# A change to a kernel

A Trainium2 kernel in Tile for eight cores. Each change is traced through the code before it is run; then its result is given, and at the end why.

## The inputs

From the reference program:

~~~python
kernel_name = 'mk_cond_seq_d2_seqx_r4_2e5cb8'
~~~

The reference program's inputs, by name, type and shape, before any split over the cores:

~~~text
x: bfloat16 [2, 1024, 256]
cond_2048: bfloat16 [2, 512]
mask_BxS_ff1: bfloat16 [2, 1024]
mask_BxSx1_fk1: bfloat16 [2, 1024, 1]
L0_cond_norm_w: bfloat16 [256]
L0_cond_norm_b: bfloat16 [256]
L0_cond_q_w: bfloat16 [256, 256]
L0_cond_q_b: bfloat16 [256]
L0_cond_k_w: bfloat16 [256, 256]
L0_cond_k_b: bfloat16 [256]
L0_cond_v_w: bfloat16 [256, 256]
L0_cond_v_b: bfloat16 [256]
L0_cond_emb_w: bfloat16 [512, 512]
L0_cond_emb_b: bfloat16 [512]
L0_cond_sb_norm_w: bfloat16 [256]
L0_cond_sb_norm_b: bfloat16 [256]
L0_cond_out_w: bfloat16 [256, 256]
L0_cond_out_b: bfloat16 [256]
L1_cond_ln_w: bfloat16 [256]
L1_cond_ln_b: bfloat16 [256]
L1_cond_Wq: bfloat16 [256, 256]
L1_cond_bq: bfloat16 [256]
L1_cond_Wk: bfloat16 [256, 256]
L1_cond_bk: bfloat16 [256]
L1_cond_Wv: bfloat16 [256, 256]
L1_cond_bv: bfloat16 [256]
L1_cond_W_emb: bfloat16 [512, 512]
L1_cond_b_emb: bfloat16 [512]
L1_cond_ln2_w: bfloat16 [256]
L1_cond_ln2_b: bfloat16 [256]
L1_cond_W_out: bfloat16 [256, 256]
L1_cond_b_out: bfloat16 [256]
~~~

## The kernel

This version passes the check below.

~~~python
import math
from contextlib import ExitStack
import ml_dtypes
import numpy as np
from concourse import bass, mybir
from concourse.masks import make_identity
from concourse.kernels.custom_comms.operand import DstId, remote_transfer
from concourse.libnrt import PhysicalAddress, get_dma_mask_from_physical, logical_to_physical_core_id
AF = mybir.ActivationFunctionType
OP = mybir.AluOpType
AX = mybir.AxisListType
ET = mybir.EngineType
F32 = mybir.dt.float32
I32 = mybir.dt.int32
BF = mybir.dt.bfloat16
EPS = 1e-5
SHIFT = 24.0
GROUPS = [list(range(8))]
def input_shard_spec():
    return {
        "x": ("core_a", ("core_b", "hbm"), None),
        "cond_2048": ("core_a", None),
        "mask_BxS_ff1": ("core_a", None),
        "mask_BxSx1_fk1": ("core_a", None, None),
    }
def chip_of(arm):
    rank = arm.logical % 8
    phys = lambda r: logical_to_physical_core_id(arm.logical - rank + r, arm.node_id_4, trn_type="TRN2")
    assert phys(rank) == int(arm) % 128 and all(phys(r) // 8 == phys(rank) // 8 for r in range(8))
    return rank, phys(rank), phys
def run(*gens):
    res = [None] * len(gens)
    live = list(range(len(gens)))
    while live:
        for i in list(live):
            try:
                next(gens[i])
            except StopIteration as e:
                res[i] = e.value
                live.remove(i)
    return res
def stagger(first, second, extras, warm):
    order = [(0, 1), (1, 1), (0, 1), (2, 1), (0, 1), (2, 1), (0, 1), (3, 1), (2, 1), (1, 1), (0, 1), (1, 2), (2, 1), (0, 2), (2, 1), (1, 1), (0, 1), (1, 3)]
    gens = [first, second]
    for i, n in order:
        for _ in range(n):
            extras.pop(0)() if i == 2 else warm() if i == 3 else next(gens[i])
    return run(first, second)
def kernel(tc, ins, outs):
    nc = tc.nc
    x, out = ins["x"], outs[0]
    ctab = np.zeros((128, 8), np.float32)
    for p in range(128):
        ctab[p, (p // 16) % 4] = 1.0
        ctab[p, 4 + p // 32] = 1.0
    const_dram = nc.inline_tensor(ctab.astype(ml_dtypes.bfloat16), name="ctab")
    with (
        tc.sbuf_pool(name="w", bufs=1) as wp,
        tc.sbuf_pool(name="a", bufs=2) as ap,
        tc.psum_pool(name="pss", bufs=2) as pss,
        tc.psum_pool(name="psa", bufs=2) as psa,
        tc.psum_pool(name="psm", bufs=2) as psm,
        tc.manual_schedule(engines={ET.PE, ET.Activation, ET.DVE, ET.SP, ET.Pool}),
    ):
        def bank(name, dt=F32):
            return psm.tile([128, 512] if dt == F32 else [128, 1024], dt, name=name, tag="m")
        def abank(name, dt=F32):
            return psa.tile([128, 512] if dt == F32 else [128, 1024], dt, name=name, tag="acc")
        def sbank(name, dt=F32):
            return pss.tile([128, 1024] if dt == F32 else [128, 2048], dt, name=name, tag="s")
        wq = wp.tile([128, 2, 256], BF, name="wq")
        wk = wp.tile([128, 2, 256], BF, name="wk")
        wv = wp.tile([128, 2, 256], BF, name="wv")
        ct = wp.tile([128, 8], BF, name="ct")
        pcv = lambda w: w.rearrange("(c p) n -> p c n", p=128)
        par, ind = ct[:, 0:4], ct[:, 4:8]
        identity = wp.tile([128, 128], BF, name="identity")
        make_identity(nc, identity[:])
        ident = identity[:]
        xq = wp.tile([128, 2, 256], BF, name="xq")
        nc.sync.dma_start(out=xq[:], in_=x[0].rearrange("(t p) d -> p t d", p=128))
        nc.scalar.dma_start(out=wk[:], in_=pcv(ins["L0_cond_k_w"][:, :]))
        rows1 = wp.tile([4, 128], BF, name="rows1")
        rowsq = wp.tile([2, 128], BF, name="rowsq")
        for t_, k, eng in ((rows1[0:2, :], "L0_cond_norm_w", nc.sync), (rows1[2:4, :], "L0_cond_norm_b", nc.scalar)):
            eng.dma_start(out=t_, in_=ins[k][:].rearrange("(c p) -> c p", p=128))
        nc.sync.dma_start(out=wq[:], in_=pcv(ins["L0_cond_q_w"][:, :]))
        nc.scalar.dma_start(out=rowsq[:], in_=ins["L0_cond_q_b"][:].rearrange("(c p) -> c p", p=128))
        nc.scalar.dma_start(out=ct[:], in_=const_dram[:, :])
        rowsm = wp.tile([8, 128], BF, name="rowsm")
        nc.sync.dma_start(out=rowsm[:], in_=ins["mask_BxS_ff1"][0].rearrange("(r p) -> r p", p=128))
        kq = [wp.tile([128, 2, 2, 128], BF, name=f"kq{i}") for i in range(4)]
        vq = [wp.tile([128, 2, 16, 17], BF, name=f"vq{i}") for i in range(4)]
        kvx = ExitStack()
        cckv = kvx.enter_context(tc.collective(replica_groups=GROUPS, shared_outs=[t_[:] for t_ in kq[1:] + vq[1:]], sems=6, alternate_barrier_sems=True))
        def send_quarter(qs, sems):
            for arm in tc.SwitchCoreId([ET.Pool], n=256):
                rank, src, phys = chip_of(arm)
                taken, transfers = 0, []
                for i in range(1, 4):
                    r = (rank & 4) + ((rank - i) & 3)
                    free = get_dma_mask_from_physical(src, phys(r)) & ~taken
                    mask = sum(1 << e for e in [e for e in range(16) if free >> e & 1][:4])
                    taken |= mask
                    to = PhysicalAddress.from_phys(phys(r))
                    transfers.append(remote_transfer(dst_ids=[DstId(rid=to.rid, pnc=to.pnc)], dma_engine_mask=mask, remote_sem=sems[i - 1].sem, src=qs[0][:], dst=qs[i][:]))
                cckv.remote_dma_fused(transfers)
        pid_sp = nc.sync.partition_id()
        nc.sync.dma_start(out=wv[:], in_=pcv(ins["L0_cond_v_w"][:, :]))
        def brow(name):
            t = wp.tile([128, 256], BF, name="b_" + name)
            nc.sync.dma_start(out=t[:], in_=ins[name][:].partition_broadcast(128))
            return t
        vb = brow("L0_cond_v_b")
        rows2 = wp.tile([24, 128], BF, name="rows2")
        r = 0
        rix = {}
        for k, ap_ in [("cond", ins["cond_2048"][0])] + [(k, ins[k][:]) for k in [
                "L0_cond_emb_b", "L0_cond_sb_norm_w", "L0_cond_sb_norm_b",
                "L1_cond_ln_w", "L1_cond_ln_b", "L1_cond_b_emb", "L1_cond_ln2_w", "L1_cond_ln2_b"]]:
            n = ap_.shape[0] // 128
            nc.sync.dma_start(out=rows2[r:r + n, :], in_=ap_.rearrange("(c p) -> c p", p=128))
            rix[k] = r
            r += n
        m1row = wp.tile([2, 128], BF, name="m1row")
        nc.sync.dma_start(out=m1row[:], in_=ins["mask_BxSx1_fk1"][0, bass.ds((pid_sp & 3) * 256, 256), 0].rearrange("(t p) -> t p", p=128))
        def wload(name, nk):
            t = wp.tile([128, nk, ins[name].shape[1]], BF, name="w_" + name)
            nc.sync.dma_start(out=t[:], in_=pcv(ins[name][:, :]))
            return t
        wo0 = wload("L0_cond_out_w", 2)
        we0 = wload("L0_cond_emb_w", 4)
        ob0 = brow("L0_cond_out_b")
        wk1 = wload("L1_cond_Wk", 2)
        wv1 = wload("L1_cond_Wv", 2)
        we1 = wload("L1_cond_W_emb", 4)
        wq1 = wload("L1_cond_Wq", 2)
        bv1 = brow("L1_cond_bv")
        bq1 = brow("L1_cond_bq")
        wo1 = wload("L1_cond_W_out", 2)
        bo1 = brow("L1_cond_b_out")
        zt = wp.tile([128, 512], BF, name="zt")
        nc.vector.memset(zt[:], 0.0)
        pid_v = nc.vector.partition_id()
        act0 = wp.tile([1, 1], F32, name="act0")
        nc.vector.memset(act0[:], 0.0)
        nc.scalar.activation(act0[:], act0[:], AF.Exp)
        v1 = wp.tile([128, 2, 8, 33], BF, name="v1")
        nc.gpsimd.memset(v1[:, :, :, 32:33], 1.0)
        mhalf = wp.tile([128, 2], F32, name="mhalf")
        nc.gpsimd.memset(mhalf[:], -0.5)
        ebase = wp.tile([128, 2], F32, name="ebase")
        nc.gpsimd.memset(ebase[:], math.e)
        def g_rstd(src, name, centre=None, scale=None):
            s6 = ap.tile([128, 6], F32, name="s6_" + name, tag="s6", bufs=4)
            mv = ap.tile([128, 2], F32, name="mv_" + name, tag="mv", bufs=8)
            ve = ap.tile([128, 1], F32, name="ve_" + name, tag="ve", bufs=4)
            rs = ap.tile([128, 1], F32, name="rs_" + name, tag="rs", bufs=8)
            nc.vector.bn_stats(s6[:], src)
            yield
            nc.vector.bn_aggr(mv[:], s6[:])
            yield
            nc.vector.tensor_scalar(ve[:], mv[:, 1:2], EPS, None, OP.add)
            nc.gpsimd.tensor_tensor(rs[:], ve[:], mhalf[:, 0:1], OP.pow)
            if centre is not None:
                nc.vector.scalar_tensor_tensor(centre, src, mv[:, 0:1], scale, OP.subtract, OP.mult)
            yield
            return mv[:, 0:1], rs[:]
        def g_diag(src, scale, name):
            xc = ap.tile([128, 256], BF, name="xc_" + name, tag="xc", bufs=4)
            dg = ap.tile([128, 128], BF, name="dg_" + name, tag="dg", bufs=4)
            _, rs = yield from g_rstd(src, name, xc[:], scale)
            nc.vector.tensor_scalar(dg[:], ident, rs, None, OP.mult)
            yield
            return xc, dg
        def g_norm(src, name):
            mean, rs = yield from g_rstd(src, name)
            xh = ap.tile([128, 256], BF, name="xh_" + name, tag="xh", bufs=6)
            nc.vector.tensor_scalar(xh[:], src, mean, rs, OP.subtract, OP.mult)
            yield
            return xh
        def warm(n, name, cols=512):
            w = sbank("warm" + name)
            for _ in range(n):
                nc.tensor.matmul(w[:, 0:cols], lhsT=zt[:, 0:128], rhs=zt[:, 0:cols], start=True, stop=True)
        nw = lambda c: c1[:, c:c + 1]
        nb = lambda c: c1[:, 2 + c:3 + c]
        qb = lambda c: c1q[:, c:c + 1]
        qp = wp.tile([128, 2, 2, 4, 128], BF, name="qp")
        parb = par.unsqueeze(2).to_broadcast([128, 4, 128])
        warm(7, "0")
        c1 = wp.tile([128, 4], F32, name="c1")
        c1q = wp.tile([128, 2], F32, name="c1q")
        pt = bank("pt_r1", BF)
        nc.tensor.transpose(pt[:, 0:4], rows1[:], ident[0:4, 0:4])
        warm(2, "1", 256)
        mcol = wp.tile([128, 2], F32, name="mcol")
        kw = wp.tile([128, 2], F32, name="kw")
        vbm = wp.tile([128, 2, 256], BF, name="vbm")
        xTo = [[wp.tile([128, 128], BF, name=f"xTo{t}{c}") for c in range(2)] for t in range(2)]
        def v_evac(m, pv):
            nc.vector.scalar_tensor_tensor(vq[0][:, m, :, 0:16], pv.rearrange("p (h d) -> p h d", h=16), mcol[:, m:m + 1], vbm[:, m, :].rearrange("p (h d) -> p h d", h=16), OP.mult, OP.add)
        def own_tp(t, xh, alloc, act):
            tp = [alloc(f"tpo{t}{c}", BF) for c in range(2)]
            for c in range(2):
                nc.tensor.transpose(tp[c][:, 0:128], xh[:, c * 128:c * 128 + 128], ident)
            if act:
                nc.scalar.activation(xTo[t][0][:], tp[0][:, 0:128], AF.Identity, bias=nb(0), scale=nw(0))
            else:
                nc.vector.tensor_scalar(xTo[t][0][:], tp[0][:, 0:128], nw(0), nb(0), OP.mult, OP.add)
            nc.scalar.activation(xTo[t][1][:], tp[1][:, 0:128], AF.Identity, bias=nb(1), scale=nw(1))
        def own_mm(t, c, w, p):
            for k in range(2):
                nc.tensor.matmul(p[:, 0:128], lhsT=w[:, k, c * 128:c * 128 + 128], rhs=xTo[t][k][:], start=k == 0, stop=k == 1)
        def own_qmm(t, c, alloc):
            pq = alloc(f"pqo{t}{c}")
            own_mm(t, c, wq, pq)
            return pq
        def own_qev(t, c, pq):
            nc.vector.scalar_tensor_tensor(qp[:, t, c], pq[:, 0:128].unsqueeze(1).to_broadcast([128, 4, 128]), qb(c), parb, OP.add, OP.mult)
        def own_vmm(t, alloc):
            pv = alloc(f"pvo{t}")
            for k in range(2):
                nc.tensor.matmul(pv[:, 0:256], lhsT=xTo[t][k][:], rhs=wv[:, k, :], start=k == 0, stop=k == 1)
            return pv
        def own_vev(t, pv):
            v_evac(t, pv[:, 0:256])
        def masks():
            pm = bank("pt_m", BF)
            nc.tensor.transpose(pm[:, 0:8], rowsm[:], ident[0:8, 0:8])
            return pm
        def masks1(pm):
            nc.vector.tensor_copy(mcol[:], pm[:, bass.ds((pid_v & 3) * 2, 2)])
        def masks2():
            nc.vector.tensor_tensor(mcol[:], mcol[:], kw[:], OP.mult)
            nc.vector.tensor_copy(vq[0][:, :, :, 16], kw[:].unsqueeze(2).to_broadcast([128, 2, 16]))
        def own_vbm(t):
            nc.vector.tensor_scalar(vbm[:, t, :], vb[:], mcol[:, t:t + 1], 0.0, OP.mult, OP.add)
        seq = [(p, t) for p, t in [(0, 0), (0, 1), (1, 0), (1, 1), (2, 0), (3, 0), (2, 1), (3, 1)]]
        units = [(t, 2 * p + ml, c) for p, t in seq for ml in range(2) for c in range(2)]
        NU = len(units)
        stile = {}
        acc = [None, None]
        seen = [0, 0]
        def emit_s(k):
            t, m, c = units[k]
            s = sbank(f"s{k}").rearrange("p (j a n) -> p j a n", j=2, a=4)
            stile[k] = s
            for j in range(2):
                r = slice(64 * j, 64 * j + 64)
                nc.tensor.matmul(s[:, j], lhsT=kq[m // 2][r, c, m % 2, :], rhs=qp[r, t, c], start=True, stop=True)
        def emit_exp(k):
            s = stile.pop(k)
            pe = ap.tile([128, 8, 128], BF, name=f"p{k}", tag="pe", bufs=6)
            nc.scalar.activation(pe[:].rearrange("p a n -> p (a n)"), s.rearrange("p a b n -> p (a b n)"), AF.Exp, bias=-SHIFT)
            return pe
        def emit_pv(k, pe):
            t, m, c = units[k]
            if acc[t] is None:
                acc[t] = abank(f"acc{t}")
            seen[t] += 1
            for j in range(8):
                h = 8 * c + j
                nc.tensor.matmul(acc[t][:, 17 * h:17 * h + 17], lhsT=pe[:, j, :], rhs=vq[m // 2][:, m % 2, h, :], start=seen[t] == 1 and j == 0, stop=seen[t] >= 15, skip_group_check=True)
        gn = [g_norm(xq[:, t, :], f"o{t}") for t in range(2)]
        for _ in range(3):
            next(gn[0])
        for _ in range(3):
            next(gn[1])
        nc.vector.tensor_copy(c1[:], pt[:, 0:4])
        xh0 = run(gn[0])[0]
        own_tp(0, xh0, bank, False)
        xh1 = run(gn[1])[0]
        warm(2, "2", 256)
        ptq = abank("pt_q", BF)
        nc.tensor.transpose(ptq[:, 0:2], rowsq[:], ident[0:2, 0:2])
        pk = sbank("pko00")
        own_mm(0, 0, wk, pk)
        nc.scalar.activation(kq[0][:, 0, 0, :], pk[:, 0:128], AF.Copy)
        pq00 = own_qmm(0, 0, sbank)
        nc.vector.tensor_copy(c1q[:], ptq[:, 0:2])
        own_qev(0, 0, pq00)
        own_tp(1, xh1, abank, True)
        pk = bank("pko01")
        own_mm(0, 1, wk, pk)
        nc.scalar.activation(kq[0][:, 1, 0, :], pk[:, 0:128], AF.Copy)
        pq01 = own_qmm(0, 1, bank)
        emit_s(0)
        pm = masks()
        pko1 = [abank(f"pko1{c}") for c in range(2)]
        for c in range(2):
            own_mm(1, c, wk, pko1[c])
        pq10 = own_qmm(1, 0, bank)
        own_qev(0, 1, pq01)
        masks1(pm)
        nc.gpsimd.tensor_scalar(kw[:], mcol[:], -1.0, 1.0e6, OP.add, OP.mult)
        nc.gpsimd.tensor_tensor(kw[:], ebase[:], kw[:], OP.pow)
        emit_s(1)
        pv0 = own_vmm(0, bank)
        nc.vector.tensor_copy(kq[0][:, 0, 1, :], pko1[0][:, 0:128])
        nc.vector.tensor_copy(kq[0][:, 1, 1, :], pko1[1][:, 0:128])
        send_quarter(kq, cckv.sems[0:3])
        c2 = wp.tile([128, 26], F32, name="c2")
        c2c = lambda k, c: c2[:, rix[k] + c:rix[k] + c + 1]
        m1c = c2[:, 24:26]
        sc = wp.tile([128, 4], BF, name="sc")
        kmb = wp.tile([128, 2], F32, name="kmb")
        m1k = wp.tile([128, 2], F32, name="m1k")
        k1w = wp.tile([128, 2], F32, name="k1w")
        vbm1 = wp.tile([128, 2, 256], BF, name="vbm1")
        r0 = wp.tile([128, 2, 256], F32, name="r0")
        halves = [wp.tile([128, 512], BF, name=f"hf{i}") for i in range(2)]
        oner = wp.tile([128, 128], BF, name="oner")
        nc.gpsimd.memset(oner[:], 1.0 / 128)
        def g_cond():
            pt = bank("pt_r2", BF)
            nc.tensor.transpose(pt[:, 0:24], rows2[:], ident[0:24, 0:24])
            nc.tensor.transpose(pt[:, 24:26], m1row[:], ident[0:2, 0:2])
            nc.vector.tensor_copy(c2[:], pt[:, 0:26])
            yield
            ctn = wp.tile([128, 4], F32, name="ctn")
            cc0 = c2[:, rix["cond"]:rix["cond"] + 4]
            nc.scalar.activation(ctn[:], cc0, AF.Tanh, scale=0.5)
            nc.vector.scalar_tensor_tensor(ctn[:], ctn[:], 1.0, cc0, OP.add, OP.mult)
            nc.vector.tensor_scalar(sc[:], ctn[:], 0.5, None, OP.mult)
            nc.vector.tensor_scalar(kmb[:], m1c, -1.0, 1.0e6, OP.add, OP.mult)
            yield
            hbs = []
            for li, (we, kb, kw_, kb2) in enumerate([(we0, "L0_cond_emb_b", "L0_cond_sb_norm_w", "L0_cond_sb_norm_b"), (we1, "L1_cond_b_emb", "L1_cond_ln2_w", "L1_cond_ln2_b")]):
                pe_ = bank("pe_" + kb)
                for j in range(4):
                    for k in range(4):
                        nc.tensor.matmul(pe_[:, j:j + 1], lhsT=we[:, k, j * 128:j * 128 + 128], rhs=sc[:, k:k + 1], start=k == 0, stop=k == 3)
                    if j < 3:
                        yield
                e = wp.tile([128, 4], F32, name="e_" + kb)
                f = 1.0 if li else 0.5
                nc.vector.tensor_tensor(e[:], pe_[:, 0:4], c2[:, rix[kb]:rix[kb] + 4], OP.add)
                g = wp.tile([128, 4], F32, name="g_" + kb)
                hf = wp.tile([128, 4], F32, name="hc_" + kb)
                hb = wp.tile([128, 4, 128], BF, name="hb_" + kb)
                nc.gpsimd.tensor_scalar(g[:, 0:2], e[:, 0:2], f, f, OP.mult, OP.add)
                nc.gpsimd.tensor_scalar(g[:, 2:4], e[:, 2:4], f, 0.0, OP.mult, OP.add)
                nc.gpsimd.tensor_tensor(hf[:, 0:2], g[:, 0:2], c2[:, rix[kw_]:rix[kw_] + 2], OP.mult)
                nc.gpsimd.tensor_tensor(hf[:, 2:4], g[:, 0:2], c2[:, rix[kb2]:rix[kb2] + 2], OP.mult)
                nc.gpsimd.tensor_tensor(hf[:, 2:4], hf[:, 2:4], g[:, 2:4], OP.add)
                nc.gpsimd.tensor_copy(hb[:], hf[:].unsqueeze(2).to_broadcast([128, 4, 128]))
                hbs.append(hb)
                yield
            for li, hb in enumerate(hbs):
                ph = bank(f"ph{li}")
                for j in range(4):
                    nc.tensor.matmul(ph[:, 128 * j:128 * j + 128], lhsT=hb[:, j, :], rhs=ident, start=True, stop=True)
                nc.vector.tensor_copy(halves[li][:], ph[:])
                yield
        allg = [wp.tile([128, 8, 256], BF, name=f"allg{t}") for t in range(2)]
        r01 = wp.tile([128, 2, 256], F32, name="r01")
        mean256 = wp.tile([128, 128], BF, name="mean256")
        nc.gpsimd.memset(mean256[:], 1.0 / 256)
        blk = wp.tile([128, 128], BF, name="blk")
        lnbb = wp.tile([128, 2, 128], BF, name="lnbb")
        wsc = {w: wp.tile([128, 2, 256], BF, name=f"wsc{w}") for w in "kvq"}
        wfc = {w: wp.tile([128, 2, 256], BF, name=f"wfc{w}") for w in "kvq"}
        bqf = wp.tile([128, 256], F32, name="bqf")
        bvf = wp.tile([128, 256], F32, name="bvf")
        def g_fold():
            for w, src in (("k", wk1), ("v", wv1), ("q", wq1)):
                for c in range(2):
                    nc.gpsimd.tensor_scalar(wsc[w][:, c, :], src[:, c, :], c2c("L1_cond_ln_w", c), 0.0, OP.mult, OP.add)
            for c in range(2):
                nc.gpsimd.tensor_copy(lnbb[:, c, :], c2c("L1_cond_ln_b", c).to_broadcast([128, 128]))
            nc.gpsimd.tensor_copy(blk[:].rearrange("p (i l) -> p i l", i=4), ind.unsqueeze(2).to_broadcast([128, 4, 32]))
            nc.gpsimd.memset(allg[0][:], 0.0)
            yield
            def centre(w):
                pc = bank("pc_" + w)
                for c in range(2):
                    nc.tensor.matmul(pc[:, 0:256], lhsT=mean256[:], rhs=wsc[w][:, c, :], start=c == 0, stop=c == 1)
                nc.vector.tensor_tensor(wfc[w][:], wsc[w][:], pc[:, 0:256].unsqueeze(1).to_broadcast([128, 2, 256]), OP.subtract)
            for w in "kvq":
                centre(w)
                if w == "k":
                    nc.gpsimd.memset(allg[1][:], 0.0)
                yield
            for t in range(2):
                nc.gpsimd.tensor_tensor(r0[:, t, :], xq[:, t, :], ob0[:], OP.add)
            for t in range(2):
                nc.gpsimd.tensor_tensor(r01[:, t, :], r0[:, t, :], bo1[:], OP.add)
            for bf, w, b in ((bvf, wv1, bv1), (bqf, wq1, bq1)):
                pb = bank("pb_" + bf.name)
                for c in range(2):
                    nc.tensor.matmul(pb[:, 0:256], lhsT=lnbb[:, c, :], rhs=w[:, c, :], start=c == 0, stop=c == 1)
                nc.vector.tensor_tensor(bf[:], pb[:, 0:256], b[:], OP.add)
                yield
        def g_tail(yv, rz, H, half, resid, wo, name, dt_out, hidden=False, silu=False):
            if rz is not None:
                dh = 256 // H
                yn = ap.tile([128, 256], F32, name="yn_" + name, tag="yn")
                nc.vector.tensor_tensor(yn[:].rearrange("p (h d) -> p h d", h=H), yv, rz.unsqueeze(2).to_broadcast([128, H, dh]), OP.mult)
                yv = yn[:]
                yield
            xc, dg = yield from g_diag(yv, half[:, 0:256], name)
            tp = (bank if hidden else sbank)("tp_" + name)
            hs = ap.tile([128, 2, 128], BF, name="hs_" + name, tag="hs")
            v = tp[:, 0:256].rearrange("p (c n) -> p c n", c=2) if hidden else tp.rearrange("p (c n) -> p c n", c=2)[:, :, 0:128]
            for c in range(2):
                nc.tensor.matmul(v[:, c], lhsT=half[:, 256 + c * 128:384 + c * 128], rhs=oner[:], start=True, stop=False)
                if hidden:
                    nc.tensor.matmul(v[:, c], lhsT=xc[:, c * 128:c * 128 + 128], rhs=dg[:], start=False, stop=True)
            if not hidden:
                for c in range(2):
                    nc.tensor.matmul(v[:, c], lhsT=xc[:, c * 128:c * 128 + 128], rhs=dg[:], start=False, stop=True)
            yield
            if silu:
                for c in range(2):
                    nc.scalar.activation(hs[:, c], v[:, c], AF.Silu)
            else:
                th = ap.tile([128, 2, 128], F32, name="th_" + name, tag="th")
                nc.scalar.activation(th[:], v, AF.Tanh)
                if not hidden:
                    yield
                for c in range(2):
                    nc.vector.scalar_tensor_tensor(hs[:, c], th[:, c], 1.0, v[:, c], OP.add, OP.mult)
            yield
            po = bank("po_" + name)
            for k in range(2):
                nc.tensor.matmul(po[:, 0:256], lhsT=hs[:, k, :], rhs=wo[:, k, :], start=k == 0, stop=k == 1)
            xo = ap.tile([128, 256], dt_out, name="xo_" + name, tag="xo_" + name)
            nc.vector.tensor_tensor(xo[:], po[:, 0:256], resid, OP.add)
            yield
            return xo, po
        rall = wp.tile([128, 50], F32, name="rall")
        def g_tail0(t, hidden):
            a = acc[t][:, 0:272].rearrange("p (h e) -> p h e", e=17)
            rz = rall[:, 16 * t:16 * t + 16]
            nc.vector.reciprocal(rz, a[:, :, 16])
            yield
            return (yield from g_tail(a[:, :, 0:16], rz, 16, halves[0], r0[:, t, :], wo0, f"t0{t}", BF, hidden))
        eqT = wp.tile([128, 2, 2, 128], BF, name="eqT")
        ek = wp.tile([128, 2, 256], BF, name="ek")
        r1 = wp.tile([128, 2, 256], F32, name="r1")
        rzq = rall[:, 32:48].rearrange("p (t h) -> p t h", t=2)
        attp = [None]
        x1 = [None, None]
        stat = [None, None]
        eq = {}
        def g_front(t):
            name = f"f{t}"
            x1b, po = x1[t]
            xt = ap.tile([128, 2, 128], BF, name="xr_" + name, tag="xr")
            if t == 0:
                tp = bank("tp_" + name, BF)
                for c in range(2):
                    nc.tensor.transpose(tp[:, 128 * c:128 * c + 128], x1b[:, c * 128:c * 128 + 128], ident)
                nc.vector.tensor_copy(xt[:].rearrange("p c n -> p (c n)"), tp[:, 0:256])
                resid1(0)
            else:
                tp = [sbank(f"tp{c}_" + name, BF) for c in range(2)]
                for c in range(2):
                    nc.tensor.transpose(tp[c][:, 0:128], x1b[:, c * 128:c * 128 + 128], ident)
                for c in range(2):
                    nc.scalar.activation(xt[:, c, :], tp[c][:, 0:128], AF.Copy)
            yield
            pk = bank("pk1_" + name)
            pv = sbank("pv1_" + name)
            pq = (abank if t else bank)("pq1_" + name)[:, 0:256]
            def mm(w, p):
                for k in range(2):
                    nc.tensor.matmul(p, lhsT=xt[:, k, :], rhs=wfc[w][:, k, :], start=k == 0, stop=k == 1)
            mm("k", pk[:, 0:256])
            mm("v", pv[:, 0:256])
            stat[t] = pq, mm
            yield
            mean, rs = yield from g_rstd(x1b[:], name)
            stat[t] = rs
            nc.scalar.activation(ek[:, t, :], pk[:, 0:256], AF.Exp, bias=kmb[:, t:t + 1], scale=rs)
            yield
            nc.vector.scalar_tensor_tensor(v1[:, t, :, 0:32], pv[:, 0:256].rearrange("p (h d) -> p h d", h=8), rs, bvf[:].rearrange("p (h d) -> p h d", h=8), OP.mult, OP.add)
            yield
            for h in range(8):
                c, i = h // 4, h % 4
                nc.tensor.matmul(attp[0][32 * i:32 * i + 32, c * 33:c * 33 + 33], lhsT=ek[:, t, 32 * h:32 * h + 32], rhs=v1[:, t, h, :], start=t == 0 and c == 0, stop=t == 1, skip_group_check=True)
            yield
        def resid1(t):
            nc.vector.tensor_tensor(r1[:, t, :], x1[t][1][:, 0:256], r01[:, t, :], OP.add)
        def g_q1(t):
            x1b, po = x1[t]
            pq, mm = stat[t]
            mm("q", pq)
            yield
            q = ap.tile([128, 8, 32], F32, name=f"q{t}", tag="q")
            flat = q[:].rearrange("p h d -> p (h d)")
            nc.vector.scalar_tensor_tensor(flat, pq, stat[t], bqf[:], OP.mult, OP.add)
            yield
            e = ap.tile([128, 8, 32], BF, name=f"eq{t}", tag="eq")
            nc.scalar.activation(e[:].rearrange("p h d -> p (h d)"), flat, AF.Exp)
            yield
            z = ap.tile([128, 8], F32, name=f"qz{t}", tag="qz")
            nc.vector.tensor_reduce(z[:], e[:], axis=AX.X, op=OP.add)
            yield
            nc.vector.reciprocal(rzq[:, t, :], z[:])
            yield
            (nc.vector if t else nc.gpsimd).tensor_tensor(e[:], e[:], rzq[:, t, :].unsqueeze(2).to_broadcast([128, 8, 32]), OP.mult)
            yield
            tp = sbank(f"tq{t}", BF)
            for c in range(2):
                nc.tensor.transpose(tp[:, 128 * c:128 * c + 128], e[:, 4 * c:4 * c + 4, :].rearrange("p h d -> p (h d)"), ident)
            yield
            nc.scalar.activation(eqT[:, :, t, :], tp[:, 0:256].rearrange("p (c n) -> p c n", c=2), AF.Copy)
            yield
        def g_a():
            x1[0] = yield from g_tail0(0, True)
            yield from g_front(0)
        plan = {}
        def put(k0, g, n):
            for i in range(n):
                plan.setdefault(k0 + i, []).append(g)
        gc, gw = g_cond(), g_fold()
        order = [(5, gc), (7, gc), (9, gc), (10, gc), (11, gc), (12, gc), (13, gc), (14, gc), (16, gc), (18, gc), (21, gc), (26, gc)]
        order += [(9, gw), (15, gw), (17, gw), (19, gw), (20, gw), (24, gw)]
        for k, g in order:
            put(k, g, 1)
        def fill(t, n):
            for o, w in ((272, 240), (272, 64))[:n]:
                nc.tensor.matmul(acc[t][:, o:o + w], lhsT=zt[:, 0:128], rhs=zt[:, 0:w], start=False, stop=False, skip_group_check=True)
        def pfill(tile, n, first=False):
            for i in range(n):
                nc.tensor.matmul(tile[:, 256:512], lhsT=zt[:, 0:128], rhs=zt[:, 0:256], start=first and i == 0, stop=False, skip_group_check=True)
        def wfill(n):
            if wf[1] is None:
                wf[1] = sbank("wf1")
            for _ in range(n):
                nc.tensor.matmul(wf[1][:, 0:256], lhsT=zt[:, 0:128], rhs=zt[:, 0:256], start=True, stop=True)
        def step(g, n=1):
            for _ in range(n):
                next(g)
        ga = None
        wf = [None, None]
        pes = {}
        pvs = {0: [], 1: [], 2: [0], 3: [1], 4: [2, 3], 5: [4], 6: [5, 6]}
        for k in range(NU):
            pes[k] = emit_exp(k)
            if k == 0:
                emit_s(2)
                pq11 = own_qmm(1, 1, abank)
                pv1 = own_vmm(1, abank)
                own_qev(1, 0, pq10)
                masks2()
                own_vbm(0)
                own_vbm(1)
                own_vev(0, pv0)
            if k == 23:
                emit_pv(k, pes[k])
            if 0 < k < NU - 2:
                emit_s(k + 2)
            if k == 1:
                own_vev(1, pv1)
                own_qev(1, 1, pq11)
                send_quarter(vq, cckv.sems[3:6])
                for i in range(1, 4):
                    cckv.wait_inc(cckv.sems[i - 1], 4, acquire=[kq[i][:]])
                for i in range(1, 4):
                    cckv.wait_inc(cckv.sems[i + 2], 4, acquire=[vq[i][:]])
                kvx.close()
            if k != 23:
                for i in pvs.get(k, [k]):
                    emit_pv(i, pes.pop(i))
            if k < 23:
                for g in plan.get(k, []):
                    next(g, None)
            if k == 23:
                ga = g_a()
            if k == 31:
                attp[0] = abank("attp")
                pfill(attp[0], 1, True)
            if k >= 23:
                step(ga, {23: 3, 24: 2, 25: 1, 26: 1, 27: 0, 28: 1, 29: 1, 30: 2, 31: 2}.get(k, 0))
                for g in plan.get(k, []):
                    next(g, None)
            if k == 28:
                step(ga)
            for _ in range({1: 2, 3: 1}.get(k, 0)):
                if wf[0] is None:
                    wf[0] = bank("wf")
                nc.tensor.matmul(wf[0][:], lhsT=zt[:, 0:128], rhs=zt[:], start=True, stop=True)
            if 2 <= k <= 23 and k not in (3, 4, 6, 15, 17, 19, 20, 21, 23) or k in (25, 27, 28, 29):
                fill(1 if k > 10 else 0, 1 if 8 < k < 23 else 2)
        def g_b():
            x1[1] = yield from g_tail0(1, False)
            yield from g_front(1)
        gb = g_b()
        gq = [g_q1, g_q1]
        def merge(order):
            for w in order.split():
                i, n = w[0], int(w[1:])
                if i == "f":
                    pfill(attp[0], n)
                elif i in "qs":
                    t = i == "s"
                    if gq[t] is g_q1:
                        gq[t] = g_q1(int(t))
                    step(gq[t], n)
                else:
                    step(ga if i == "a" else gb, n)
        merge("f3 q1 f2 b2 a1 b3 f4 a1 b1 q1 b1 a1 f2 b1 f1 b1 q1 b1 f4 b1 f2 b1 s1 f1 b3 q1 q1 q1 f2 b1 b1 s1 b1")
        att = wp.tile([128, 66], F32, name="att")
        nc.vector.tensor_copy(att[:], attp[0][:, 0:66])
        every = wp.tile([128, 4, 66], F32, name="every")
        with tc.collective(replica_groups=GROUPS, shared_outs=[every[:]], sems=1, alternate_barrier_sems=True) as cc:
            for arm in tc.SwitchCoreId([ET.Pool], n=256):
                rank, src, phys = chip_of(arm)
                taken, transfers = 0, []
                for r in range(rank & 4, (rank & 4) + 4):
                    free = get_dma_mask_from_physical(src, phys(r)) & ~taken
                    mask = sum(1 << e for e in [e for e in range(16) if free >> e & 1][:4])
                    taken |= mask
                    to = PhysicalAddress.from_phys(phys(r))
                    transfers.append(remote_transfer(dst_ids=[DstId(rid=to.rid, pnc=to.pnc)], dma_engine_mask=mask, remote_sem=cc.sems[0].sem, src=att[:], dst=every[:, rank & 3, :]))
                cc.remote_dma_fused(transfers)
            cc.wait_inc(cc.sems[0], 16, acquire=[every[:]])
        merge("s1 f4 q1 f2 q1 s1 f2 s1 f2 s1 f4 s1 f2 s1")
        nc.scalar.activation(act0[:], act0[:], AF.Silu)
        asum = wp.tile([128, 2, 33], F32, name="asum")
        zs = wp.tile([128, 2], F32, name="zs")
        nc.vector.tensor_reduce(zs[:], every[:].rearrange("p s (c e) -> p c e s", c=2)[:, :, 32, :], axis=AX.X, op=OP.add)
        nc.vector.tensor_reduce(asum[:].rearrange("p a b -> p (a b)"), every[:].rearrange("p s f -> p f s"), axis=AX.X, op=OP.add)
        rk = rall[:, 48:50]
        nc.vector.reciprocal(rk, zs[:])
        abd = wp.tile([128, 2, 128], BF, name="abd")
        indb = ind.unsqueeze(2).to_broadcast([128, 4, 32])
        def make_abd(asum, rk):
            for c in range(2):
                nc.vector.scalar_tensor_tensor(abd[:, c, :].rearrange("p (i l) -> p i l", i=4), asum[:, c, 0:32].unsqueeze(1).to_broadcast([128, 4, 32]), rk[:, c:c + 1], indb, OP.mult, OP.mult)
        make_abd(asum, rk)
        fl = wp.tile([1, 1], F32, name="fl")
        fall = wp.tile([1, 8, 1], F32, name="fall")
        fint = wp.tile([1, 1], I32, name="fint")
        onec = wp.tile([128, 1], BF, name="onec")
        nc.gpsimd.memset(onec[:], 1.0)
        cl = wp.tile([128, 50], F32, name="cl")
        ok = wp.tile([128, 50], F32, name="ok")
        nc.gpsimd.tensor_scalar(cl[:], rall[:], 1e-30, 1e20, OP.max, OP.min)
        flx = ExitStack()
        okm = wp.tile([128, 1], BF, name="okm")
        ccf = []
        def flag():
            nc.vector.tensor_tensor(ok[:], cl[:], rall[:], OP.is_equal)
        def flag0():
            nc.vector.tensor_reduce(okm[:], ok[:], axis=AX.X, op=OP.min)
        def flag1():
            pf = abank("pf")
            nc.tensor.matmul(pf[0:1, 0:1], lhsT=okm[:], rhs=onec[:], start=True, stop=True)
            nc.scalar.activation(fl[:], pf[0:1, 0:1], AF.Copy)
            cc = flx.enter_context(tc.collective(replica_groups=GROUPS, shared_outs=[fall[:]], sems=1, alternate_barrier_sems=True))
            ccf.append((cc, cc.remote_dma_broadcast_einops(fall[:], fl[:], remote_sem=cc.sems[0], repeat="R p f -> S p R f")))
        def flag2():
            cc, inc = ccf[0]
            cc.wait_inc(cc.sems[0], inc, acquire=[fall[:]])
            flx.close()
        of = out.rearrange("b s d -> (b s) d").rearrange("(r t p) d -> t p r d", t=2, p=128)
        py = [None, None]
        def g_out(t, pre="t"):
            py[t] = abank(f"py{pre}{t}")
            for c in range(2):
                nc.tensor.matmul(py[t][:, c * 128:c * 128 + 128], lhsT=eqT[:, c, t, :], rhs=abd[:, c, :], start=True, stop=True)
            yield
            yv = py[t][:, 0:256]
            xo = yield from g_tail(yv.rearrange("p (h d) -> p h d", h=8) if pre == "s" else yv, rzq[:, t, :] if pre == "s" else None, 8, halves[1], r1[:, t, :], wo1, f"{pre}1{t}", BF, silu=True)
            return xo[0]
        def slow():
            pl = pid_v & 4
            onesr = wp.tile([1, 128], BF, name="onesr")
            nc.vector.memset(onesr[:], 1.0)
            mrow = wp.tile([128, 4, 256], BF, name="s_mrow")
            for i in range(4):
                nc.sync.dma_start(out=mrow[:, i, :], in_=ins["mask_BxS_ff1"][0, bass.ds(((pid_sp + i) & 3) * 256, 256)].partition_broadcast(128))
            m1b = wp.tile([128, 256], BF, name="s_m1b")
            nc.sync.dma_start(out=m1b[:], in_=ins["mask_BxSx1_fk1"][0, bass.ds((pid_sp & 3) * 256, 256), 0].partition_broadcast(128))
            mb = wp.tile([128, 1024], F32, name="s_mb")
            nc.vector.tensor_scalar(mb[:], mrow[:].rearrange("p a b -> p (a b)"), -1.0, 1.0e6, OP.add, OP.mult)
            mb1 = wp.tile([128, 256], F32, name="s_mb1")
            nc.vector.tensor_scalar(mb1[:], m1b[:], -1.0, 1.0e6, OP.add, OP.mult)
            kk = wp.tile([128, 2, 256], F32, name="s_kk")
            x1s = []
            for t in range(2):
                nc.gpsimd.tensor_scalar(vbm1[:, t, :], bv1[:], m1c[:, t:t + 1], 0.0, OP.mult, OP.add)
            for t in range(2):
                sacc = abank(f"s_acc{t}")
                z = ap.tile([128, 16], F32, name=f"s_z{t}", tag="s_z")
                for h in range(16):
                    c, j = h // 8, (h % 8) // 4
                    r = slice(64 * j, 64 * j + 64)
                    ps = sbank(f"s_s{t}{h}")
                    for g in range(4):
                        nc.tensor.matmul(ps[:, 256 * g:256 * g + 256], lhsT=qp[r, t, c, h % 4, :], rhs=kq[g][r, c, :, :], start=True, stop=True)
                    sm = ap.tile([128, 1024], F32, name=f"s_m{t}{h}", tag="s_m")
                    nc.vector.tensor_tensor(sm[:], ps[:], mb[:], OP.add)
                    mx = ap.tile([128, 1], F32, name=f"s_x{t}{h}", tag="s_x")
                    nc.vector.tensor_reduce(mx[:], sm[:], axis=AX.X, op=OP.max)
                    nc.vector.tensor_scalar(mx[:], mx[:], -1.0, None, OP.mult)
                    pe = ap.tile([128, 1024], BF, name=f"s_p{t}{h}", tag="s_p")
                    nc.scalar.activation(pe[:], sm[:], AF.Exp, bias=mx[:], accum_out=z[:, h:h + 1])
                    pt_ = bank(f"s_t{t}{h}", BF)
                    for m in range(8):
                        nc.tensor.transpose(pt_[:, 128 * m:128 * m + 128], pe[:, 128 * m:128 * m + 128], ident)
                    pT = ap.tile([128, 8, 128], BF, name=f"s_pT{t}{h}", tag="s_pT")
                    nc.vector.tensor_copy(pT[:].rearrange("p m n -> p (m n)"), pt_[:])
                    for m in range(8):
                        nc.tensor.matmul(sacc[:, 16 * h:16 * h + 16], lhsT=pT[:, m, :], rhs=vq[m // 2][:, m % 2, h, 0:16], start=h == 0 and m == 0, stop=m == 7, skip_group_check=True)
                rz = ap.tile([128, 16], F32, name=f"s_rz{t}", tag="s_rz")
                nc.vector.reciprocal(rz[:], z[:])
                x1s.append(run(g_tail(sacc[:, 0:256].rearrange("p (h e) -> p h e", e=16), rz[:], 16, halves[0], r0[:, t, :], wo0, f"s0{t}", F32, True))[0][0])
                xh = run(g_norm(x1s[t][:], f"s_f{t}"))[0]
                xt = [ap.tile([128, 128], BF, name=f"s_xt{t}{c}", tag=f"s_xt{c}") for c in range(2)]
                for c in range(2):
                    tp = bank(f"s_tp{t}{c}", BF)
                    nc.tensor.transpose(tp[:, 0:128], xh[:, c * 128:c * 128 + 128], ident)
                    nc.vector.tensor_scalar(xt[c][:], tp[:, 0:128], c2c("L1_cond_ln_w", c), c2c("L1_cond_ln_b", c), OP.mult, OP.add)
                for c in range(2):
                    pk = bank(f"s_pk{t}{c}")
                    for k in range(2):
                        nc.tensor.matmul(pk[:, 0:128], lhsT=wk1[:, k, c * 128:c * 128 + 128], rhs=xt[k][:], start=k == 0, stop=k == 1)
                    nc.vector.tensor_tensor(kk[:, c, 128 * t:128 * t + 128], pk[:, 0:128], mb1[:, 128 * t:128 * t + 128], OP.add)
                pv = bank(f"s_pv{t}")
                for k in range(2):
                    nc.tensor.matmul(pv[:, 0:256], lhsT=xt[k][:], rhs=wv1[:, k, :], start=k == 0, stop=k == 1)
                nc.vector.scalar_tensor_tensor(v1[:, t, :, 0:32], pv[:, 0:256].rearrange("p (h d) -> p h d", h=8), m1c[:, t:t + 1], vbm1[:, t, :].rearrange("p (h d) -> p h d", h=8), OP.mult, OP.add)
                pq = bank(f"s_pq{t}")
                for k in range(2):
                    nc.tensor.matmul(pq[:, 0:256], lhsT=xt[k][:], rhs=wq1[:, k, :], start=k == 0, stop=k == 1)
                q = ap.tile([128, 8, 32], F32, name=f"s_q{t}", tag="s_q")
                nc.vector.tensor_tensor(q[:].rearrange("p h d -> p (h d)"), pq[:, 0:256], bq1[:], OP.add)
                qm = ap.tile([128, 8], F32, name=f"s_qm{t}", tag="s_qm")
                nc.vector.tensor_reduce(qm[:], q[:], axis=AX.X, op=OP.max)
                nc.vector.tensor_tensor(q[:], q[:], qm[:].unsqueeze(2).to_broadcast([128, 8, 32]), OP.subtract)
                eq = ap.tile([128, 256], BF, name=f"s_eq{t}", tag="s_eq")
                nc.scalar.activation(eq[:], q[:].rearrange("p h d -> p (h d)"), AF.Exp)
                nc.vector.tensor_reduce(qm[:], eq[:].rearrange("p (h d) -> p h d", h=8), axis=AX.X, op=OP.add)
                nc.vector.reciprocal(rzq[:, t, :], qm[:])
                for c in range(2):
                    tp = bank(f"s_tq{t}{c}", BF)
                    nc.tensor.transpose(tp[:, 0:128], eq[:, c * 128:c * 128 + 128], ident)
                    nc.vector.tensor_copy(eqT[:, c, t, :], tp[:, 0:128])
                nc.gpsimd.tensor_tensor(r1[:, t, :], x1s[t][:], bo1[:], OP.add)
            def exchange(dst, src):
                with tc.collective(replica_groups=GROUPS, shared_outs=[dst[:]], sems=1) as cc:
                    inc = cc.remote_dma_broadcast_einops(dst[:], src[:], remote_sem=cc.sems[0], repeat="R p f -> S p R f")
                    cc.wait_inc(cc.sems[0], inc, acquire=[dst[:]])
            km = wp.tile([128, 2], F32, name="s_km")
            nc.vector.tensor_reduce(km[:], kk[:], axis=AX.X, op=OP.max)
            kma = wp.tile([128, 8, 2], F32, name="s_kma")
            exchange(kma, km)
            kmx = wp.tile([128, 2], F32, name="s_kmx")
            nc.vector.tensor_reduce(kmx[:], kma[:, bass.ds(pl, 4), :].rearrange("p s f -> p f s"), axis=AX.X, op=OP.max)
            nc.vector.tensor_scalar(kmx[:], kmx[:], -1.0, None, OP.mult)
            ekT = wp.tile([128, 2, 256], BF, name="s_ekT")
            for c in range(2):
                nc.scalar.activation(ekT[:, c, :], kk[:, c, :], AF.Exp, bias=kmx[:, c:c + 1])
            sat = abank("s_at")
            for t in range(2):
                tp = bank(f"s_tk{t}", BF)
                for c in range(2):
                    nc.tensor.transpose(tp[:, 128 * c:128 * c + 128], ekT[:, c, 128 * t:128 * t + 128], ident)
                nc.vector.tensor_copy(ek[:, t, :], tp[:, 0:256])
                for h in range(8):
                    c, i = h // 4, h % 4
                    nc.tensor.matmul(sat[32 * i:32 * i + 32, c * 33:c * 33 + 33], lhsT=ek[:, t, 32 * h:32 * h + 32], rhs=v1[:, t, h, :], start=t == 0 and c == 0, stop=t == 1, skip_group_check=True)
            sats = wp.tile([128, 66], F32, name="s_ats")
            nc.vector.tensor_copy(sats[:], sat[:, 0:66])
            sata = wp.tile([128, 8, 66], F32, name="s_ata")
            exchange(sata, sats)
            ss = wp.tile([128, 2, 33], F32, name="s_ss")
            nc.vector.tensor_reduce(ss[:].rearrange("p a b -> p (a b)"), sata[:, bass.ds(pl, 4), :].rearrange("p s f -> p f s"), axis=AX.X, op=OP.add)
            srk = wp.tile([128, 2], F32, name="s_rk")
            nc.vector.reciprocal(srk[:], ss[:, :, 32])
            make_abd(ss, srk)
            sx = run(g_out(0, "s"), g_out(1, "s"))
            sg = [wp.tile([128, 8, 256], BF, name=f"s_g{t}") for t in range(2)]
            for t in range(2):
                exchange(sg[t], sx[t])
                nc.sync.dma_start(out=of[t], in_=sg[t][:])
        xos = stagger(g_out(0), g_out(1), [flag, flag0, flag1, flag2, lambda: resid1(1)], lambda: wfill(8))
        for t in range(2):
            (nc.sync if t else nc.scalar).dma_start(out=of[t][:, 0, :], in_=xos[t][:])
        with tc.collective(replica_groups=GROUPS, shared_outs=[a_[:] for a_ in allg], sems=2, alternate_barrier_sems=True) as cc:
            for arm in tc.SwitchCoreId([ET.Pool], n=256):
                rank, src, phys = chip_of(arm)
                legal = get_dma_mask_from_physical(src, phys(0))
                eng = [e for e in range(16) if legal >> e & 1][-8:]
                to = PhysicalAddress.from_phys(phys(0))
                for t in range(2):
                    cc.remote_dma(allg[t][:, rank, :], xos[t][:], remote_sem=cc.sems[t], pid=to.pnc, routing_id=to.rid, dma_engine_mask=sum(1 << e for e in eng))
                if rank == 0:
                    for t in range(2):
                        cc.wait_inc(cc.sems[t], 8 * 8, acquire=[allg[t][:]])
        for t in range(2):
            (nc.sync if t else nc.scalar).dma_start(out=of[t][:, 1:8, :], in_=allg[t][:, 1:8, :])
        ftot = wp.tile([1, 1], F32, name="ftot")
        nc.vector.tensor_reduce(ftot[:], fall[:].rearrange("p r f -> p (r f)"), axis=AX.X, op=OP.add)
        nc.vector.tensor_scalar(fint[:], ftot[:], 1023.5, None, OP.is_lt)
        bad = nc.values_load(fint[:], min_val=0, max_val=1)
        with tc.If(bad > 0):
            slow()
~~~

## The check

Each version is built for the chip and then run in the instruction-level simulator with its race detector on. The run must end, and the outputs must be finite and agree with the reference within bounds. A version can fail by a data race, a semaphore race, a deadlock, NaN or inf, wrong values, a read of memory that it has not written, or a refusal by the build. The simulator fills memory that was never written with NaN and refuses most reads of bytes that still belong to an earlier tile. Tile gives a tile its slot at its first write; tiles of one tag take their slots in the order in which the code first writes them, while other ready work may be reordered; a deadlock over slots is found when the kernel is built.

## Change 1, to the kernel above

~~~diff
--- before.py
+++ after.py
@@ -786,13 +786,13 @@
             for arm in tc.SwitchCoreId([ET.Pool], n=256):
                 rank, src, phys = chip_of(arm)
                 legal = get_dma_mask_from_physical(src, phys(0))
-                eng = [e for e in range(16) if legal >> e & 1][-8:]
+                eng = [e for e in range(16) if legal >> e & 1]
                 to = PhysicalAddress.from_phys(phys(0))
                 for t in range(2):
                     cc.remote_dma(allg[t][:, rank, :], xos[t][:], remote_sem=cc.sems[t], pid=to.pnc, routing_id=to.rid, dma_engine_mask=sum(1 << e for e in eng))
                 if rank == 0:
                     for t in range(2):
-                        cc.wait_inc(cc.sems[t], 8 * 8, acquire=[allg[t][:]])
+                        cc.wait_inc(cc.sems[t], sum(bin(get_dma_mask_from_physical(phys(r), phys(0))).count("1") for r in range(8)), acquire=[allg[t][:]])
         for t in range(2):
             (nc.sync if t else nc.scalar).dma_start(out=of[t][:, 1:8, :], in_=allg[t][:, 1:8, :])
         ftot = wp.tile([1, 1], F32, name="ftot")
~~~

### Trace

1. Hunk inventory.
 - `eng` drops its `[-8:]`, so `dma_engine_mask` in the two `cc.remote_dma` calls carries every legal engine from `src` to `phys(0)`. Touched: `allg[0]`, `allg[1]`, `xos[t]`, `cc.sems[0]`, `cc.sems[1]`.
 - The count of rank 0's `cc.wait_inc(cc.sems[t], ...)` goes from 64 to a sum of popcounts over eight sources. No tile, tag, PSUM bank or shape changes.

2. What does one engine add to a remote semaphore? In the `att` exchange each of four senders uses a mask of 4 engines and the wait is `cc.wait_inc(cc.sems[0], 16`; 4 × 4 = 16. In `send_quarter` one sender with 4 engines meets a wait of 4. In the old final gather eight senders with 8 engines meet `8 * 8`. The unit is one per engine in the mask, for both the fused and the plain form.

3. Does the new sum match the senders' masks? Sender r has `src` equal to `phys(r)` by `return rank, phys(rank), phys`, and builds `legal = get_dma_mask_from_physical(src, phys(0))`. The waiter evaluates `get_dma_mask_from_physical(phys(r), phys(0))`, with the same argument order. For r = 0 it is the self-transfer mask, for r = 3 one inside the group, for r = 7 one from the other group. Each sender keeps bits 0 to 15 only, while `bin(...).count("1")` counts every bit. Could there be a bit above 15? The Trainium skill's page "DMA: Bandwidth & Descriptors" gives 16 SDMA engines per NeuronCore, so a mask of a core's engines has 16 bits. If all are legal the sum is 8 × 16 = 128; if the other group has 8, it is 4 × 16 + 4 × 8 = 96. Both sides follow the same function.

4. Does `phys` in the waiting arm describe the same chip? `phys` maps `arm.logical - rank + r`, and the assertion `phys(r) // 8 == phys(rank) // 8` puts all eight on one chip. In the rank 0 arm `phys(0)` is its own core, as it is every sender's target. The values are Python integers when the arm is traced, so the wait gets a constant.

5. Can a wait pass early? In this collective `cc.sems[t]` receives only the t transfers of the eight ranks: t = 0 goes to `sems[0]`, t = 1 to `sems[1]`. Only the full total satisfies it, so every engine's last write has landed. The DMA page says only the full count means the data landed and warns about several DMAs sharing a semaphore; here the wait takes the sum of all of them, so no partial count is taken for completion. Other ranks wait on nothing, as before.

6. Can the transfer be spread over the wider mask? Each moves [128, 256] bf16, 512 bytes per partition. With 8 engines that is 16 partitions each, with 16 it is 8 each. Is a count such as 12 or 14 possible? The `att` loop removes `taken` engines and needs four full sets of 4 to reach 16 on the receiver, and its last destination must accept whichever four remain. That uses all 16 engines, and suggests full masks inside a group. Masks across groups have at least 8 bits, since the old count of 64 was met. Their exact size is produced by a function not printed, so an uneven split stays unresolved.

7. Do more engines create overlapping writes? The destination is `allg[t][:, rank, :]`, bytes 512·rank to 512·rank + 511 of each partition: rank 0 from 0, rank 3 from 1536, rank 7 from 3584. They are disjoint. The earlier `nc.gpsimd.memset(allg[t][:], 0.0)` sits before the collective's entry, unchanged. Sources `xos[0]` and `xos[1]` are only read, here and by the `of[t][:, 0, :]` stores.

8. Do both transfers on the same engines, or the flag broadcast, interfere? The old code already put t = 0 and t = 1 on one set of eight. Each has its own semaphore and destination. The flag's `flag2` waits for `inc` and closes before the gather. The later read `allg[t][:, 1:8, :]` follows the acquire on rank 0; other ranks read memory cleared by the memset.

9. Weighing. Per semaphore, increments and wait are derived from the same masks, whatever their sizes. The riskiest access is the rank 0 read of `allg[t][:, 1:8, :]` after the wider transfers, covered by the `wait_inc` with the summed popcounts. The residual risk is a mask size that does not divide 128 partitions. The forecast is a pass.

Verdict before the run: it passes the check (chance of passing: 85 in 100).

### Result

The version passed the check.

## Why change 1 passed

A near version deadlocked:

~~~text
concourse.bass_interp.DeadlockException: Deadlock detected!
 Core 0 deadlocked waiting for Sem101 (collective_0_88), sem=100 is_ge 132 in instruction I-9909
 Core 0 deadlocked waiting for Sem102 (collective_1_88), sem=100 is_ge 132 in instruction I-9911
~~~

From that version to this one:

~~~diff
--- before.py
+++ after.py
@@ -793,5 +793,5 @@
                 if rank == 0:
                     for t in range(2):
-                        cc.wait_inc(cc.sems[t], 8 * len(eng), acquire=[allg[t][:]])
+                        cc.wait_inc(cc.sems[t], sum(bin(get_dma_mask_from_physical(phys(r), phys(0))).count("1") for r in range(8)), acquire=[allg[t][:]])
         for t in range(2):
             (nc.sync if t else nc.scalar).dma_start(out=of[t][:, 1:8, :], in_=allg[t][:, 1:8, :])
~~~

The easiest break was the count that rank 0 announces for `cc.sems[t]`. After the change each sender uses all its legal engines towards `phys(0)`, and that number depends on the sender. The right total is `sum(bin(get_dma_mask_from_physical(phys(r), phys(0))).count("1") for r in range(8))`, which calls the same function with the same arguments as each sender's `legal`.

The near version announced `8 * len(eng)`, rank 0's own mask length times eight. Its message gives `sem=100 is_ge 132` on both semaphores, so 32 increments never came. With `len(eng)` 16 the product is 128, which leaves 4 of the 132 as a base value (inferred). The arrivals are then 96, likely 4 × 16 from rank 0's group and 4 × 8 from the other.

The deciding rule comes from the settled facts and the message: `cc.wait_inc` only declares the gain; the later `allg` stores, and the kernel's end, wait for it. An announced total above what the senders add is never reached. In the original kernel `[-8:]` cut every mask to eight engines, so `8 * 8` held.

On a chip. No chip run of this version is shown, and a pass in the simulator leaves that open.

The trace in hindsight. The forecast was right. Step 3 decided it: sender masks and the sum use one function with one argument order, and its hypothetical 96 fits the message. Step 5 says "Other ranks wait on nothing": the join pads the other arms to the largest total, and their later `allg` stores wait for that padded count. Step 8 says `flag2` "waits for `inc`": `wait_inc` only declares it, and the read of `fall` for `ftot` waits. Neither slip alters the finding. Step 6 rested on the unprinted mask function; the run settles the doubt about transfers over the wider masks, and the near message shows the sum is 32 short of eight times rank 0's own mask.

To carry over. When a gather's senders take their engine masks from the legal routes, compare the announced count with the sum of every sender's own mask, not with the receiver's mask times the number of cores.
